# A change to a kernel

A Trainium2 kernel in raw Bass for eight cores. Each change is traced through the code before it is run; then its result is given, and at the end why.

## The inputs

From the reference program:

~~~python
kernel_name = 'mk_seq_preln_d1_jaxref_1024_e58395'
def setup_inputs(seed: int = 0):
    np.random.seed(seed)
    _w = jnp.asarray
    def _L0_attn_setup():
        import jax, jax.numpy as jnp
        import numpy as np
        DIM = 1024
        HEADS = 16
        key = jax.random.key(seed)
        k1, k2, k3, k4 = jax.random.split(key, 4)
        x = jax.random.normal(k1, (4, 4096, DIM), dtype=jnp.float32)
        W_qkv = jax.random.normal(k2, (3 * DIM, DIM), dtype=jnp.float32) * (1.0 / np.sqrt(DIM))
        W_proj = jax.random.normal(k3, (DIM, DIM), dtype=jnp.float32) * (1.0 / np.sqrt(DIM))
        b_proj = jax.random.normal(k4, (DIM,), dtype=jnp.float32) * 0.01
        return {'x': x, 'W_qkv': W_qkv, 'W_proj': W_proj, 'b_proj': b_proj}
    _L0_attn_in = _L0_attn_setup()
    def _L0_ffn_setup():
        import jax, jax.numpy as jnp
        import numpy as np
        B, S, D, O, E, K = (4, 2048, 1024, 1024, 8, 2)
        key = jax.random.key(seed)
        ks = jax.random.split(key, 5)
        scale_in = 1.0 / np.sqrt(D)
        x = jax.random.normal(ks[0], (B, S, D), dtype=jnp.float32)
        gate_w = jax.random.uniform(ks[1], (E, D), jnp.float32, -scale_in, scale_in)
        gate_b = jax.random.uniform(ks[2], (E,), jnp.float32, -scale_in, scale_in)
        expert_w = jax.random.uniform(ks[3], (E, D, O), jnp.float32, -scale_in, scale_in)
        expert_b = jax.random.uniform(ks[4], (E, O), jnp.float32, -scale_in, scale_in)
        return {'x': x, 'gate_w': gate_w, 'gate_b': gate_b, 'expert_w': expert_w, 'expert_b': expert_b}
    _L0_ffn_in = _L0_ffn_setup()
    _d = {
        "L0_attn_x": _L0_attn_in["x"],
        "L0_attn_W_qkv": _L0_attn_in["W_qkv"],
        "L0_attn_W_proj": _L0_attn_in["W_proj"],
        "L0_attn_b_proj": _L0_attn_in["b_proj"],
        "L0_ffn_gate_w": _L0_ffn_in["gate_w"],
        "L0_ffn_gate_b": _L0_ffn_in["gate_b"],
        "L0_ffn_expert_w": _L0_ffn_in["expert_w"],
        "L0_ffn_expert_b": _L0_ffn_in["expert_b"],
    }
    _x0 = _d["L0_attn_x"]
    _d["L0_attn_x"] = jax.random.normal(jax.random.fold_in(jax.random.key(seed), 1), (32, 2048, 1024), dtype=_x0.dtype)
    del _x0
    return _d
~~~

## The kernel

This version passes the check below. Parts that the changes do not touch are left out, as marked.

~~~python
import numpy as np
import concourse.bass as bass
import concourse.mybir as mybir
F32 = mybir.dt.float32
BF16 = mybir.dt.bfloat16
I32 = mybir.dt.int32
U8 = mybir.dt.uint8
AF = mybir.ActivationFunctionType
ALU = mybir.AluOpType
AX = mybir.AxisListType
SBUF_BYTES = 229376
SBUF_BASE = 16384 + 512
B, S, D, H, E, O = 4, 2048, 1024, 16, 8, 1024
N = B * S
DT, NT, NCH, TPC, CH = D // 128, S // 128, 4, 4, 512
NPAIR = H // 2
TT = B * NT
NC = TT // TPC
EPS, ZEPS = 1e-5, 1e-6
J = (N + E * 127) // 128
# ... lines 21 to 27 stand in the diff
    nc = bass.Bass("TRN2", target_bir_lowering=False,
                   dynamic_dma_scratch_size=16384)
    def dram(name, shape, dt, kind):
        return nc.dram_tensor(name, shape, dt, kind=kind).ap()
    x_d = dram("x", [N, D], F32, "ExternalInput")
    wkvT_d = dram("wkvT", [D, 2 * D], F32, "ExternalInput")
    wqT_d = dram("wqT", [D, D], F32, "ExternalInput")
    wpT_d = dram("wpT", [D, D], F32, "ExternalInput")
    bproj_d = dram("bproj", [1, D], F32, "ExternalInput")
    gwT_d = dram("gwT", [D, E], F32, "ExternalInput")
    gb_d = dram("gb", [1, E], F32, "ExternalInput")
    ew_d = dram("ew", [E, D, O], F32, "ExternalInput")
    eb_d = dram("eb", [1, E * O], F32, "ExternalInput")
# ... lines 41 to 53 stand in the diff
        return nc.alloc_sbuf_tensor_at(name, shape, dt, offset=offset).ap()
    def bump(name, shape, dt, nbytes):
        a = at(name, shape, dt, cur[0])
        cur[0] = (cur[0] + nbytes + 31) & ~31
# ... lines 58 to 76 stand in the diff
    x2 = [bump(f"x2_{i}", [128, D], F32, 4096) for i in range(NX2)]
    n2_at = cur[0]
# ... lines 79 to 85 stand in the diff
    kvT = bump("kvT", [128, D], BF16, 2048)
    ks = bump("ks", [128, D], BF16, 2048)
    cb = bump("cb_s", [128, 512], BF16, 1024)
    cf = bump("cf_s", [128, 500], F32, 2000)
    gw = bump("gw", [128, DT * E], BF16, DT * E * 2)
    gbb = bump("gbb", [128, E], F32, E * 4)
# ... lines 92 to 99 left out
    lg = bump("lg", [128, 32], F32, 128)
    ga = bump("ga", [128, 32], F32, 128)
    gm = bump("gm", [128, 16], F32, 64)
    ed = bump("ed", [128, 4], F32, 16)
    oh = [bump(f"oh{i}", [128, 64], BF16, 128) for i in range(2)]
    pre = [bump(f"pre{i}", [128, 64], BF16, 128) for i in range(2)]
    rt = bump("rt", [128, 64], F32, 256)
    rowf = bump("rowf", [128, 8], F32, 32)
    ridx = [bump(f"ridx{i}", [128, 8], I32, 32) for i in range(2)]
    ent = [bump(f"ent{i}", [128, 16], F32, 64) for i in range(2)]
    cnt = bump("cnt", [128, 16], F32, 64)
    cum = bump("cum", [128, 16], F32, 64)
    gj = bump("gj", [128, 8], F32, 32)
    ecol = bump("ecol", [128, 2], BF16, 4)
    gidx = bump("gidx", [128, 2], I32, 8)
    assert cur[0] <= SBUF_BYTES, cur[0]
    stage = [at(f"stage{i}", [128, DT * 512], F32, o)
# ... lines 117 to 132 stand in the diff
    ident, upper, ones, diag = (cb[:, i * 128:(i + 1) * 128] for i in range(4))
    base_c, tie_c, tok_c = cf[:, 0:64], cf[:, 64:72], cf[:, 72:136]
    j_c, kj_c, tri_c = cf[:, 136:137], cf[:, 137:139], cf[:, 139:203]
    identf = cf[:, 203:203 + 128]
# ... lines 137 to 149 stand in the diff
    d_z = [sem(f"d_z{i}") for i in range(NZ)]
    d_o = [sem(f"d_o{i}") for i in range(NZ)]
    p_t1, p_kv, p_out, p_q = sem("p_t1"), sem("p_kv"), sem("p_out"), sem("p_q")
    p_d, p_kt, p_45, p_t2 = sem("p_d"), sem("p_kt"), sem("p_45"), sem("p_t2")
    p_g, p_rk, p_cnt, p_er = sem("p_g"), sem("p_rk"), sem("p_cnt"), sem("p_er")
    p_tab, p_tb, p_e = sem("p_tab"), sem("p_tb"), sem("p_e")
    v_seq, v_ini, v_wkv = sem("v_seq"), sem("v_ini"), sem("v_wkv")
    v_s1, v_n1, v_t1, v_ve = sem("v_s1"), sem("v_n1"), sem("v_t1"), sem("v_ve")
    v_kz, v_kvb, v_ks, v_kvt = sem("v_kz"), sem("v_kvb"), sem("v_ks"), sem("v_kvt")
    v_mul, v_45, v_s2, v_n2 = sem("v_mul"), sem("v_45"), sem("v_s2"), sem("v_n2")
    v_lg, v_ed, v_oh, v_rk, v_ent = sem("v_lg"), sem("v_ed"), sem("v_oh"), sem("v_rk"), sem("v_ent")
    v_gi, v_off, v_tab, v_eb, v_o = sem("v_gi"), sem("v_off"), sem("v_tab"), sem("v_eb"), sem("v_o")
    a_seq, a_r1, a_sq, a_kx = sem("a_seq"), sem("a_r1"), sem("a_sq"), sem("a_kx")
    a_qx, a_ln, a_r, a_t2 = sem("a_qx"), sem("a_ln"), sem("a_r"), sem("a_t2")
    a_r2, a_ed, a_tb = sem("a_r2"), sem("a_ed"), sem("a_tb")
    g_bp = sem("g_bp")
# ... lines 166 to 175 stand in the diff
            if u >= 3:
                order01 += [("kv", u, fc) for fc in range(4)]
# ... lines 178 to 183 left out
        for ch in range(NCH - 1):
            for m in range(TPC):
                order01 += [("q", (b * 4 + ch + 1) * 8 + 2 * m + i) for i in range(2)]
                order_p(b * NT + ch * TPC + m)
                if b + 1 < B and (ch, m) == (NCH - 2, TPC - 1):
                    order7.append(("n1", (b + 1) * NT))
    for m in range(TPC):
        order_p(TT - TPC + m)
    order7 += [("n2", TT - 1), ("rk", NC - 1)]
    pos01 = {x: i for i, x in enumerate(order01)}
    pos7 = {x: i for i, x in enumerate(order7)}
    n_sq, n_ve, sq_no, ve_no = 0, 0, {}, {}
    for x in order01:
        if x[0] == "kv" and x[2] >= 2:
# ... lines 198 to 203 left out
    def pos_m(b, p, oc):
        return b * 48 + p * 2 + oc
    def pos_pj(v, oc):
        return (v // NT) * 48 + 16 + (v % NT) * 2 + oc
    def sync_program(eng):
        def load_x1(u):
            if u >= NX1:
                eng.wait_ge(v_n1, u - NX1 + 1)
            eng.dma_start(x1[u % NX1], x_d[u * 128:(u + 1) * 128, :]).then_inc(d_x1[u % NX1], 16)
        def load_x2(v):
            if v >= NX2:
                eng.wait_ge(d_st[v % NX2], 16 * (v // NX2))
            eng.dma_start(x2[v % NX2], x_d[v * 128:(v + 1) * 128, :]).then_inc(d_x2[v % NX2], 16)
        def store(v):
            eng.wait_ge(v_n2, v + 1)
            eng.dma_start(x2s[v * 128:(v + 1) * 128, :], x2[v % NX2]).then_inc(d_st[v % NX2], 16)
            eng.dma_start(ln2s[v * 128:(v + 1) * 128, :], nrm2[v % NN2]).then_inc(d_ln[v % NN2], 16)
        def p_step(v):
            if v > 0:
# ... lines 223 to 242 stand in the diff
            for t in range(NT):
                u = b * NT + t
                if 3 <= u and u + 4 < TT:
# ... lines 246 to 276 stand in the diff
            eng.tensor_tensor(x2[v % NX2], x2[v % NX2], bp_bc, op=ALU.add).then_inc(g_bp, 1)
# ... lines 278 to 284 stand in the diff
                    ent[c % 2][:, 2 * i:2 * i + 2], None).then_inc(d_sc[c % 2], 16)
# ... lines 286 to 293 stand in the diff
                    eng.dma_start(
                        scr_we[e][:, oc * DT * 512:(oc + 1) * DT * 512].rearrange("p (t n) -> p t n", t=DT),
                        ew_d[e].rearrange("(t p) n -> p t n", p=128)[
# ... lines 297 to 309 stand in the diff
            if b > 0:
                for t in range(TPC):
                    p_step((b - 1) * NT + 12 + t)
            for ch in range(NCH - 1):
                for m in range(TPC):
# ... lines 315 to 320 stand in the diff
        eng.wait_ge(v_gi, 1)
        for k in range(2):
            eng.indirect_dma_start(
                tabg[k], None, tabr,
                bass.IndirectOffsetOnAxis(ap=gidx[0:J, k:k + 1], axis=0)).then_inc(d_tg, 16)
        for i in range(NX2):
            eng.wait_ge(d_st[i], 16 * ((TT - 1 - i) // NX2 + 1))
        for i in range(NN2):
            eng.wait_ge(d_ln[i], 16 * ((TT - 1 - i) // NN2 + 1))
        eng.wait_ge(p_t2, TT)
        eng.wait_ge(v_tab, 1)
        def gather_x(j):
            if j >= NXG:
# ... lines 334 to 368 stand in the diff
    def tensor_program(eng):
        def free01(x):
# ... lines 371 to 377 left out
            return pk[i % 2]
        def free7(x):
            i = pos7[x]
            if i > 0:
                kind, n = order7[i - 1]
                eng.wait_ge({"n1": v_t1, "n2": a_t2, "kv": v_kvt, "rk": v_rk}[kind], n + 1)
        def tr1(u):
            eng.wait_ge(v_n1, u + 1)
            free7(("n1", u))
            for dt in range(DT):
                inst = eng.transpose(p7b[:, dt * 128:(dt + 1) * 128],
                                     nrm1[u % 2][:, dt * 128:(dt + 1) * 128], ident)
# ... lines 390 to 402 stand in the diff
        def outer(u):
            eng.wait_ge(a_kx, max(kx_no["kv", u, 0], kx_no["kv", u, 1]))
            eng.wait_ge(v_ve, max(ve_no["kv", u, 2], ve_no["kv", u, 3]))
            eng.wait_ge(v_kz, u // NT + 1)
# ... lines 407 to 412 left out
            inst.then_inc(p_out, 1)
        def q(i):
            f, ch = i % 8, (i // 8) % 4
            if i == 0:
                eng.wait_ge(d_w, 32)
            bank = free01(("q", i))
# ... lines 419 to 425 stand in the diff
            f, n = i % 8, i // 8
            eng.wait_ge(a_qx, i + 1)
# ... lines 428 to 449 left out
        def proj(v):
            n, m = v // 4, v % 4
            for part in (range(DT - 1), range(DT - 1, DT)):
                eng.wait_ge(v_mul, n * 8 + part[-1] + 1)
                for oc in range(2):
                    if part[0] == 0:
                        eng.wait_ge(v_45, pos_pj(v, oc) - 1)
                    for ct in part:
                        inst = eng.matmul(
                            pk[4 + oc], q_s[n % 2][:, ct * CH + m * 128:ct * CH + (m + 1) * 128],
                            mt[:, ct * D + oc * 512:ct * D + (oc + 1) * 512],
                            start=(ct == 0), stop=(ct == DT - 1))
                    if part[0] > 0:
                        inst.then_inc(p_45, 1)
        def tr2(v):
# ... lines 465 to 469 left out
            inst.then_inc(p_t2, 1)
        def gate(v):
            m = v % 4
            eng.wait_ge(a_t2, v + 1)
            if v == 0:
                eng.wait_ge(d_gw, 16)
            if m == 0 and v > 0:
                eng.wait_ge(v_lg, v // 4)
            for dt in range(DT):
                inst = eng.matmul(pk[6][:, m * E:(m + 1) * E],
                                  l2T[v % 2][:, dt * 128:(dt + 1) * 128],
                                  gw[:, dt * E:(dt + 1) * E],
                                  start=(dt == 0), stop=(dt == DT - 1))
            inst.then_inc(p_g, 1)
        def rank(c):
            eng.wait_ge(v_oh, c + 1)
# ... lines 486 to 501 stand in the diff
        for fc in range(4):
            for u in range(3):
# ... lines 504 to 508 left out
        for b in range(B):
            for t in range(NT):
# ... lines 511 to 517 left out
                    tr1(u + 1)
                kv(u, 1)
# ... lines 520 to 530 stand in the diff
            for f in range(1, 4):
                q(q0 + f)
# ... lines 533 to 547 left out
            for ch in range(NCH - 1):
                for m in range(TPC):
                    v = b * NT + ch * TPC + m
                    i = (b * 4 + ch + 1) * 8 + 2 * m
                    q(i)
# ... lines 553 to 568 stand in the diff
        eng.matmul(pk[6][:, 0:16], ones, pre[NC % 2][:, 0:16], start=True, stop=True).then_inc(p_cnt, 1)
        eng.wait_ge(v_gi, 1)
        for k in range(2):
            inst = eng.matmul(pk[6][0:1, k * J:(k + 1) * J], ecol[:, k:k + 1], ident[:, 0:J],
                              start=True, stop=True)
        inst.then_inc(p_er, 1)
        eng.wait_ge(d_tg, 32)
        eng.wait_ge(v_rk, NC)
        for k in range(2):
            pairs = tabg[k].rearrange("j (s x) -> j x s", x=2)
            for x in range(2):
                inst = eng.transpose(pk[7][:, (x * 2 + k) * J:(x * 2 + k + 1) * J],
                                     pairs[:, x, :], identf[0:J, 0:J])
        inst.then_inc(p_tab, 1)
        regs = [[eng.alloc_register(f"pe_off{s}_{i}") for i in range(8)] for s in range(2)]
        def load_regs(j):
            n = min(8, 2 * J - j)
# ... lines 586 to 588 left out
        def tile_transpose(j):
            eng.wait_ge(d_xg[j % NXG], 16 * (j // NXG + 1))
# ... lines 591 to 627 left out
    def vector_program(eng):
        seq = [0]
        def chain(inst):
            inst.then_inc(v_seq, 1)
            seq[0] += 1
            eng.wait_ge(v_seq, seq[0])
# ... lines 634 to 638 left out
        def stats1(u):
            eng.wait_ge(d_x1[u % NX1], 16 * (u // NX1 + 1))
            stats(x1[u % NX1], st1, mv1, u, v_s1)
        def norm1(u):
            eng.wait_ge(a_r1, u + 1)
            if u >= 2:
                eng.wait_ge(p_t1, u - 1)
            eng.tensor_scalar(nrm1[u % 2], x1[u % NX1], scalar1=mv1[:, (u % 4) * 2:(u % 4) * 2 + 1],
# ... lines 647 to 662 stand in the diff
            eng.wait_ge(p_kv, kv_done[x])
            if u >= 3:
                eng.wait_ge(p_out, u - 2)
            h0 = (fc - 2) * 8
            eng.tensor_copy(
                vt[u % 3].rearrange("p (h x) -> p h x", x=65)[:, h0:h0 + 8, 0:64],
                pk[pos01[x] % 2].rearrange("p (h x) -> p h x", x=64)).then_inc(v_ve, 1)
# ... lines 670 to 704 left out
        def resid(v):
            eng.wait_ge(g_bp, v + 1)
            for oc in range(2):
                eng.wait_ge(p_45, pos_pj(v, oc) + 1)
                s = x2[v % NX2][:, oc * 512:(oc + 1) * 512]
                eng.tensor_tensor(s, s, pk[4 + oc], op=ALU.add).then_inc(v_45, 1)
            eng.wait_ge(v_45, pos_pj(v, 1) + 1)
            stats(x2[v % NX2], st2, mv2, v, v_s2)
        def norm2(v):
            eng.wait_ge(a_r2, v + 1)
            if v >= NN2:
                eng.wait_ge(p_t2, v - NN2 + 1)
                eng.wait_ge(d_ln[v % NN2], 16 * (v // NN2))
# ... lines 718 to 739 stand in the diff
                chain(eng.tensor_reduce(mx, l3, axis=AX.X, op=ALU.max))
                chain(eng.tensor_tensor(g3, l3, per_e(mx), op=ALU.is_equal))
# ... lines 742 to 748 left out
            for m in range(4):
                nxt = pre[c % 2][:, (m + 1) * 16:(m + 2) * 16] if m < 3 else pre[(c + 1) % 2][:, 0:16]
                inst = eng.tensor_tensor(nxt, pre[c % 2][:, m * 16:(m + 1) * 16],
                                         oh[c % 2][:, m * 16:(m + 1) * 16], op=ALU.add)
# ... lines 753 to 778 stand in the diff
        eng.memset(kvbd, 0.0)
        eng.memset(pre[0][:, 0:16], 0.0)
# ... lines 781 to 803 left out
        for fc in (2, 3):
            for u in range(3):
                v_evac(u, fc)
        for b in range(B):
            for t in range(NT):
# ... lines 809 to 812 left out
                    evac1(u + 1)
                if t == 0:
# ... lines 815 to 826 stand in the diff
            q_mul(q0)
# ... lines 828 to 836 left out
            q_mul(q0 + 6)
# ... lines 838 to 851 stand in the diff
        chain(eng.tensor_scalar(cnt, pk[6][:, 0:16], scalar1=1.0 / 128, scalar2=127.0 / 256,
                                op0=ALU.mult, op1=ALU.add))
        chain(eng.tensor_scalar(cnt, cnt, scalar1=BIG, scalar2=None, op0=ALU.add))
        chain(eng.tensor_scalar(cnt, cnt, scalar1=BIG, scalar2=None, op0=ALU.subtract))
        sums = ga.rearrange("p (a b) -> p a b", a=4)
# ... lines 857 to 863 left out
        chain(eng.tensor_scalar(cum, cum, scalar1=j_c, scalar2=None, op0=ALU.is_le))
        chain(eng.tensor_reduce(gj[:, 0:2], cum.rearrange("p (k e) -> p k e", e=E), axis=AX.X, op=ALU.add))
        eng.tensor_copy(ecol, gj[:, 0:2])
        chain(eng.tensor_tensor(cum, cum, cnt, op=ALU.mult))
        chain(eng.tensor_reduce(gj[:, 2:4], cum.rearrange("p (k e) -> p k e", e=E), axis=AX.X, op=ALU.add))
        chain(eng.scalar_tensor_tensor(gj[:, 4:6], gj[:, 0:2], float(BLK), kj_c, op0=ALU.mult, op1=ALU.add))
# ... lines 870 to 892 stand in the diff
            for oc in range(2):
                eng.wait_ge(p_e, 2 * j + oc + 1)
                s = z[j % NZ][:, oc * 512:(oc + 1) * 512]
                inst = eng.scalar_tensor_tensor(s, pk[(j % 3) * 2 + oc], scr[:, j:j + 1], s,
                                                op0=ALU.mult, op1=ALU.add)
            inst.then_inc(v_o, 1)
# ... lines 899 to 910 left out
    def scalar_program(eng):
        seq = [0]
        sqs = [0]
        def chain(inst):
            inst.then_inc(a_seq, 1)
            seq[0] += 1
            eng.wait_ge(a_seq, seq[0])
# ... lines 918 to 941 left out
        def recip(i):
# ... lines 943 to 945 left out
            eng.activation(r_s[i % 2], pk[2 + i % 2], AF.Ln, bias=eps_s[:, 1:2]).then_inc(a_ln, 1)
            eng.wait_ge(a_ln, i + 1)
            eng.activation(r_s[i % 2], r_s[i % 2], AF.Exp, scale=-1.0).then_inc(a_r, 1)
        def evac2(v):
            eng.wait_ge(p_t2, v + 1)
# ... lines 951 to 964 stand in the diff
        for fc in range(2):
# ... lines 966 to 971 left out
        for b in range(B):
            for t in range(NT):
# ... lines 974 to 988 stand in the diff
            for f in range(4, 8):
                q_tile(q0 + f)
# ... lines 991 to 1012 stand in the diff
            eng.wait_ge(p_tb, j + 1)
            if j >= 2:
                eng.wait_ge(p_e, 2 * (j - 1))
            else:
                eng.wait_ge(p_g, TT)
# ... lines 1018 to 1025 left out
def prep_inputs(x, W_qkv, W_proj, b_proj, gate_w, gate_b, expert_w, expert_b):
# ... lines 1027 to 1037 left out
    cb = np.zeros((128, 512), np.float32)
# ... lines 1039 to 1044 left out
    cf = np.zeros((128, 500), np.float32)
# ... lines 1046 to 1055 left out
    pad = np.zeros((TROWS, 128, 2), np.float32)
    block = np.arange(TROWS) % ((E + 1) * BLK)
# ... lines 1058 to 1064 stand in the diff
def _get_program():
    if "nc" not in _NC_CACHE:
# ... lines 1067 to 1091 left out
~~~

## The check

Each version is built for the chip and then run in the instruction-level simulator with its race detector on. The run must end, and the outputs must be finite and agree with the reference within bounds. A version can fail by a data race, a semaphore race, a deadlock, NaN or inf, wrong values, a read of memory that it has not written, or a refusal by the build. The simulator fills memory that was never written with NaN and refuses most reads of bytes that still belong to an earlier tile.

## Change 1, to the kernel above

~~~diff
--- before.py
+++ after.py
@@ -21,7 +21,7 @@
 BLK = N // 128
 TROWS = 2 * (E + 1) * BLK
 SPARE = 2 * E * 128
-NX1, NX2, NN2, NXG, NZ = 3, 5, 2, 3, 5
+NX1, NX2, NN2, NXG, NZ = 3, 5, 2, 6, 9
 WE = DT * O * 2
 BIG = 8388608.0
 def build():
@@ -41,13 +41,13 @@
     cb_d = dram("cb", [128, 512], BF16, "ExternalInput")
     cf_d = dram("cf", [128, 500], F32, "ExternalInput")
     pad_d = dram("pad", [TROWS, 256], F32, "ExternalInput")
-    zero_d = dram("zero", [SPARE, D], F32, "ExternalInput")
     out_d = dram("out", [N + SPARE, D], F32, "ExternalOutput")
-    x2s = dram("x2s", [N + SPARE, D], F32, "Internal")
+    x2s = dram("x2s", [N, D], F32, "Internal")
     o1s = dram("o1s", [N + SPARE, D], F32, "Internal")
-    ln2s = dram("ln2s", [N + SPARE, D], BF16, "Internal")
+    ln2s = dram("ln2s", [N, D], BF16, "Internal")
     tab = dram("tab", [TROWS * 128, 2], F32, "Internal")
     tabr = tab.rearrange("(r s) x -> r (s x)", s=128)
+    scr_eb = dram("scr_eb", [1, E * O], BF16, "Internal")
     scr_we = [dram(f"scr_we{e}", [128, DT * O], BF16, "Internal") for e in range(E)]
     cur = [SBUF_BASE]
     def at(name, shape, dt, offset):
@@ -58,19 +58,18 @@
         return a
     a0 = cur[0]
     wkv = bump("wkv", [128, DT * 2 * D], BF16, 2 * WE)
-    lnx = bump("lnx", [128, DT * S], BF16, 2 * WE)
-    wq = bump("wq", [128, DT * D], BF16, WE)
+    wp_at = cur[0]
+    wp = bump("wp", [128, DT * D], BF16, WE)
     x1 = [bump(f"x1_{i}", [128, D], F32, 4096) for i in range(NX1)]
     nrm1 = [bump(f"nrm1_{i}", [128, D], BF16, 2048) for i in range(2)]
-    wp_at = cur[0]
-    wp = bump("wp", [128, DT * D], BF16, WE)
-    m_at = cur[0]
-    mt = bump("mt", [128, NPAIR * D], BF16, WE)
-    assert cur[0] == a0 + E * WE
-    e_at = cur[0]
+    lnx = [bump(f"lnx{i}", [128, DT * CH], BF16, WE // 2) for i in range(NCH)]
+    wq = bump("wq", [128, DT * D], BF16, WE)
     kt = [bump(f"kt{i}", [128, D], BF16, 2048) for i in range(3)]
     vt = [bump(f"vt{i}", [128, H * 65], BF16, H * 65 * 2) for i in range(3)]
     sq = [bump(f"sq{i}", [128, 512], F32, 2048) for i in range(2)]
+    assert cur[0] >= a0 + E * WE
+    m_at = cur[0]
+    mt = bump("mt", [128, NPAIR * D], BF16, WE)
     q_at = cur[0]
     q_s = [bump(f"q{i}", [128, DT * CH], BF16, 8192) for i in range(2)]
     x2_at = cur[0]
@@ -79,7 +78,6 @@
     nrm2 = [bump(f"nrm2_{i}", [128, D], BF16, 2048) for i in range(NN2)]
     l2T = [bump(f"l2T{i}", [128, D], BF16, 2048) for i in range(2)]
     r_s = [bump(f"r{i}", [128, 512], F32, 2048) for i in range(2)]
-    bp_at = cur[0]
     bp_bc = bump("bp_bc", [128, D], F32, 4096)
     s_at = cur[0]
     kvbd = bump("kvbd", [128, D], BF16, 2048)
@@ -117,16 +115,17 @@
              for i, o in enumerate((wp_at, m_at, q_at, x2_at))]
     wall = at("wall", [128, E * WE], U8, a0)
     we = [wall[:, e * WE:(e + 1) * WE].bitcast(BF16) for e in range(E)]
-    eb8 = at("eb8", [128, E * O * 4], U8, e_at)
-    ebb = eb8.bitcast(F32)
-    assert e_at + E * O * 4 <= x2_at
-    z = [at(f"z{i}", [128, D], F32, x2_at + i * 4096) for i in range(NZ)]
+    eb8 = at("eb8", [128, E * O * 2], U8, m_at)
+    ebb = eb8.bitcast(BF16)
+    z = [at(f"z{i}", [128, D], F32, x2_at + i * 4096 if i < NX2 else q_at + (i - NX2) * 4096)
+         for i in range(NZ)]
     xg = [at(f"xg{i}", [128, D], BF16, n2_at + i * 2048) for i in range(NXG)]
     xT = [at(f"xT{i}", [128, D], BF16, n2_at + (NXG + i) * 2048) for i in range(2)]
-    assert n2_at + (NXG + 2) * 2048 <= bp_at
+    assert n2_at + (NXG + 2) * 2048 <= s_at
     tabg = [at(f"tabg{k}", [J, 256], F32, s_at + k * 1024) for k in range(2)]
     idxt = at("idxt", [128, 2 * J], I32, s_at + 2048)
     scr = at("scr", [128, 2 * J], F32, s_at + 2048 + 576)
+    idxg = at("idxg", [128, 2 * J], I32, s_at + 2048 + 1152)
     woff = at("woff", [1, 2 * J], I32, s_at + 4096)
     boff = at("boff", [1, 2 * J], I32, s_at + 4096 + 576)
     erow = at("erow", [1, 2 * J], F32, s_at + 4096 + 1152)
@@ -137,13 +136,13 @@
     pk = [nc.alloc_psum_tensor(f"pk{i}", [128, 512], F32).ap() for i in range(8)]
     p6b, p7b = pk[6].bitcast(BF16), pk[7].bitcast(BF16)
     sem = nc.alloc_semaphore
-    d_c, d_stg = sem("d_c"), [sem(f"d_stg{i}") for i in range(4)]
+    d_cb, d_cf, d_stg = sem("d_cb"), sem("d_cf"), [sem(f"d_stg{i}") for i in range(8)]
     d_x1 = [sem(f"d_x1_{i}") for i in range(NX1)]
     d_x2 = [sem(f"d_x2_{i}") for i in range(NX2)]
     d_st = [sem(f"d_st{i}") for i in range(NX2)]
     d_ln = [sem(f"d_ln{i}") for i in range(NN2)]
     d_pre, d_we, d_eb = sem("d_pre"), sem("d_we"), sem("d_eb")
-    d_w, d_gw, d_cast = sem("d_w"), sem("d_gw"), sem("d_cast")
+    d_w, d_gw, d_cast, d_ecast = sem("d_w"), sem("d_gw"), sem("d_cast"), sem("d_ecast")
     d_sc = [sem("d_sc0"), sem("d_sc1")]
     d_tg = sem("d_tg")
     d_xg = [sem(f"d_xg{i}") for i in range(NXG)]
@@ -166,10 +165,10 @@
     order01 = [("kv", u, fc) for fc in range(4) for u in range(3)]
     order7 = [("n1", 0), ("n1", 1), ("n1", 2), ("n1", 3)]
     def order_p(v):
+        if v >= 7 and v % 4 == 3:
+            order7.append(("rk", (v - 7) // 4))
         if v > 0:
             order7.append(("n2", v - 1))
-        if v >= 6 and v % 4 == 2:
-            order7.append(("rk", (v - 6) // 4))
     for b in range(B):
         for t in range(NT):
             u = b * NT + t
@@ -223,20 +222,18 @@
                 store(v - 1)
             if v + 3 < TT:
                 load_x2(v + 3)
-        eng.dma_start(cb, cb_d).then_inc(d_c, 16)
         load_x1(0)
         for fc in range(4):
-            eng.dma_start(stage[fc].rearrange("p (t n) -> p t n", t=DT),
-                          wkvT_d.rearrange("(t p) n -> p t n", p=128)[
-                              :, :, fc * 512:(fc + 1) * 512]).then_inc(d_stg[fc], 16)
-            if fc < 2:
-                load_x1(fc + 1)
-        eng.dma_start(cf, cf_d).then_inc(d_c, 16)
-        eng.dma_start(bp_bc, bproj_d.partition_broadcast(128)).then_inc(d_c, 16)
-        eng.dma_start(gbb, gb_d.partition_broadcast(128)).then_inc(d_c, 16)
+            for h in range(2):
+                eng.dma_start(
+                    stage[fc][:, h * 2048:(h + 1) * 2048].rearrange("p (t n) -> p t n", t=4),
+                    wkvT_d.rearrange("(t p) n -> p t n", p=128)[
+                        :, h * 4:h * 4 + 4, fc * 512:(fc + 1) * 512]).then_inc(d_stg[fc * 2 + h], 16)
+                if fc == 0:
+                    load_x1(h + 1)
         for u in range(3, 7):
             load_x1(u)
-        eng.wait_ge(v_wkv, 4)
+        eng.wait_ge(v_wkv, 8)
         for v in range(3):
             load_x2(v)
         for b in range(B):
@@ -246,31 +243,18 @@
                     load_x1(u + 4)
                 if u == 8:
                     eng.dma_start(tabr, pad_d).then_inc(d_pre, 16)
-                    eng.dma_start(x2s[N:N + SPARE, :], zero_d).then_inc(d_pre, 16)
-                    eng.dma_start(o1s[N:N + SPARE, :], zero_d).then_inc(d_pre, 16)
-                    eng.dma_start(ln2s[N:N + SPARE, :],
-                                  zero_d.bitcast(BF16)[:, 0:D]).then_inc(d_pre, 16)
                 if b > 0 and t < TPC:
                     p_step((b - 1) * NT + 12 + t)
-            if b == B - 1:
-                eng.wait_ge(p_kv, 4 * TT)
-                eng.wait_ge(p_t1, TT)
-                eng.wait_ge(d_cast, 32 * E)
-                for e in (0, 1, 5):
-                    eng.dma_start(we[e], scr_we[e]).then_inc(d_we, 16)
             for ch in range(NCH - 1):
                 for m in range(TPC):
                     p_step(b * NT + ch * TPC + m)
-        eng.wait_ge(p_q, 32 * B)
-        for e in (2, 3, 4):
-            eng.dma_start(we[e], scr_we[e]).then_inc(d_we, 16)
         for m in range(TPC):
             p_step(TT - TPC + m)
+        store(TT - 1)
         eng.wait_ge(p_45, 48 * B)
-        for e in (6, 7):
-            eng.dma_start(we[e], scr_we[e]).then_inc(d_we, 16)
-        store(TT - 1)
-        eng.dma_start(ebb, eb_d.partition_broadcast(128)).then_inc(d_eb, 16)
+        eng.wait_ge(d_ecast, 16)
+        eng.wait_ge(v_tab, 1)
+        eng.dma_start(ebb, scr_eb.partition_broadcast(128)).then_inc(d_eb, 16)
     def gpsimd_program(eng):
         def add_bias(v):
             eng.wait_ge(d_x2[v % NX2], 16 * (v // NX2 + 1))
@@ -278,7 +262,7 @@
         def scatter(c):
             eng.wait_ge(v_ent, c + 1)
             if c == 0:
-                eng.wait_ge(d_pre, 64)
+                eng.wait_ge(d_pre, 16)
             for i in range(8):
                 eng.indirect_dma_start(
                     tab, bass.IndirectOffsetOnAxis(ap=ridx[c % 2][:, i:i + 1], axis=0),
@@ -286,8 +270,8 @@
         def p_step(v):
             if v + 2 < TT:
                 add_bias(v + 2)
-            if v >= 6 and v % 4 == 2:
-                scatter((v - 6) // 4)
+            if v >= 8 and v % 4 == 0:
+                scatter((v - 8) // 4)
             if v % 4 == 1 and v // 4 < E:
                 e = v // 4
                 for oc in range(2):
@@ -297,13 +281,14 @@
                             :, :, oc * 512:(oc + 1) * 512]).then_inc(d_cast, 16)
         eng.dma_start(gw.rearrange("p (t n) -> p t n", t=DT),
                       gwT_d.rearrange("(t p) n -> p t n", p=128)).then_inc(d_gw, 16)
-        eng.wait_ge(d_stg[3], 16)
+        eng.wait_ge(d_stg[7], 16)
         eng.dma_start(wq.rearrange("p (t n) -> p t n", t=DT),
                       wqT_d.rearrange("(t p) n -> p t n", p=128)).then_inc(d_w, 16)
-        eng.wait_ge(v_wkv, 4)
+        eng.wait_ge(v_wkv, 8)
         eng.dma_start(wp.rearrange("p (t n) -> p t n", t=DT),
                       wpT_d.rearrange("(t p) n -> p t n", p=128)).then_inc(d_w, 16)
-        eng.wait_ge(d_c, 64)
+        eng.dma_start(scr_eb, eb_d).then_inc(d_ecast, 16)
+        eng.wait_ge(d_cf, 48)
         add_bias(0)
         add_bias(1)
         for b in range(B):
@@ -315,6 +300,7 @@
                     p_step(b * NT + ch * TPC + m)
         for m in range(TPC):
             p_step(TT - TPC + m)
+        scatter(NC - 2)
         scatter(NC - 1)
         eng.wait_ge(d_sc[0], 16 * 8 * NC // 2)
         eng.wait_ge(d_sc[1], 16 * 8 * NC // 2)
@@ -334,35 +320,36 @@
                 eng.wait_ge(p_tb, j - NXG + 1)
             eng.indirect_dma_start(
                 xg[j % NXG], None, ln2s,
-                bass.IndirectOffsetOnAxis(ap=idxt[:, j:j + 1], axis=0)).then_inc(d_xg[j % NXG], 16)
+                bass.IndirectOffsetOnAxis(ap=idxg[:, j:j + 1], axis=0)).then_inc(d_xg[j % NXG], 16)
         def gather_z(j):
             if j >= NZ:
                 eng.wait_ge(d_o[j % NZ], 16 * (j // NZ))
             eng.indirect_dma_start(
-                z[j % NZ], None, x2s if j < J else o1s,
-                bass.IndirectOffsetOnAxis(ap=idxt[:, j:j + 1], axis=0)).then_inc(d_z[j % NZ], 16)
+                z[j % NZ], None, x2s if j < J else o1s[0:N, :],
+                bass.IndirectOffsetOnAxis(ap=idxg[:, j:j + 1], axis=0)).then_inc(d_z[j % NZ], 16)
         def put(j):
             eng.wait_ge(v_o, j + 1)
             eng.indirect_dma_start(
                 o1s if j < J else out_d,
                 bass.IndirectOffsetOnAxis(ap=idxt[:, j:j + 1], axis=0),
                 z[j % NZ], None).then_inc(d_o[j % NZ], 16)
-        for j in range(2 * J):
-            if j != J:
-                gather_x(j)
-            if j == J:
-                for i in range(NZ):
-                    eng.wait_ge(d_o[i], 16 * ((J - 1 - i) // NZ + 1))
+        for j in range(J):
+            gather_x(j)
             gather_z(j)
-            if j == J - 1:
-                put(j - 3)
-                gather_x(J)
-                put(j - 2)
-                put(j - 1)
-                put(j)
-            elif j >= J + 3 or 3 <= j < J:
-                put(j - 3)
-        for j in range(2 * J - 3, 2 * J):
+            if j >= 5:
+                put(j - 5)
+        for i in range(5):
+            gather_x(J + i)
+            put(J - 5 + i)
+        for i in range(NZ):
+            eng.wait_ge(d_o[i], 16 * ((J - 1 - i) // NZ + 1))
+        for i in range(5):
+            gather_z(J + i)
+        for j in range(J + 5, 2 * J):
+            gather_x(j)
+            gather_z(j)
+            put(j - 5)
+        for j in range(2 * J - 5, 2 * J):
             put(j)
         for i in range(NZ):
             eng.wait_ge(d_o[i], 16 * ((2 * J - 1 - i) // NZ + 1))
@@ -390,13 +377,13 @@
             inst.then_inc(p_t1, 1)
         def kv(u, fc):
             eng.wait_ge(v_t1, u + 1)
-            if u < 3:
-                eng.wait_ge(v_wkv, fc + 1)
             bank = free01(("kv", u, fc))
-            t = u % NT
+            ch, m = u % NT // TPC, u % TPC
             for dt in range(DT):
+                if u < 3 and dt % 4 == 0:
+                    eng.wait_ge(v_wkv, fc * 2 + dt // 4 + 1)
                 inst = eng.matmul(
-                    bank, lnx[:, dt * S + t * 128:dt * S + (t + 1) * 128],
+                    bank, lnx[ch][:, dt * CH + m * 128:dt * CH + (m + 1) * 128],
                     wkv[:, dt * 2 * D + fc * 512:dt * 2 * D + (fc + 1) * 512],
                     start=(dt == 0), stop=(dt == DT - 1))
             inst.then_inc(p_kv, 1)
@@ -419,7 +406,7 @@
             for dt in range(DT):
                 inst = eng.matmul(
                     bank, wq[:, dt * D + f * 128:dt * D + (f + 1) * 128],
-                    lnx[:, dt * S + ch * CH:dt * S + (ch + 1) * CH],
+                    lnx[ch][:, dt * CH:(dt + 1) * CH],
                     start=(dt == 0), stop=(dt == DT - 1))
             inst.then_inc(p_q, 1)
         def den(i):
@@ -486,16 +473,15 @@
             free7(("rk", c))
             eng.matmul(pk[7][:, 0:64], upper, oh[c % 2], start=True, stop=False)
             eng.matmul(pk[7][:, 0:64], ones, pre[c % 2], start=False, stop=True).then_inc(p_rk, 1)
-        def p_front(v):
+        def p_step(v):
+            proj(v)
+            if v >= 7 and v % 4 == 3:
+                rank((v - 7) // 4)
             if v > 0:
                 tr2(v - 1)
-        def p_back(v):
-            proj(v)
-            if v >= 6 and v % 4 == 2:
-                rank((v - 6) // 4)
             if v >= 2:
                 gate(v - 2)
-        eng.wait_ge(d_c, 64)
+        eng.wait_ge(d_cb, 16)
         tr1(0)
         tr1(1)
         tr1(2)
@@ -520,11 +506,9 @@
                 if t > 0:
                     outer(u - 1)
                 kv(u, 2)
-                if over:
-                    p_front(v)
                 kv(u, 3)
                 if over:
-                    p_back(v)
+                    p_step(v)
             q0 = b * 32
             q(q0)
             outer(b * NT + NT - 1)
@@ -553,16 +537,14 @@
                     den(i - 1)
                     q(i + 1)
                     den(i)
-                    p_front(v)
-                    p_back(v)
+                    p_step(v)
                     if b + 1 < B and (ch, m) == (NCH - 2, TPC - 1):
                         tr1((b + 1) * NT)
             den(b * 32 + 31)
         for m in range(TPC):
-            p_front(TT - TPC + m)
-            p_back(TT - TPC + m)
+            p_step(TT - TPC + m)
+        gate(TT - 2)
         tr2(TT - 1)
-        gate(TT - 2)
         gate(TT - 1)
         rank(NC - 1)
         eng.wait_ge(v_lg, NC)
@@ -647,16 +629,20 @@
                               scalar2=rs1[:, u % 4:u % 4 + 1], op0=ALU.subtract,
                               op1=ALU.mult).then_inc(v_n1, 1)
         def cast(fc):
-            eng.wait_ge(d_stg[fc], 16)
-            eng.tensor_copy(wkv.rearrange("p (t n) -> p t n", t=DT)[:, :, fc * 512:(fc + 1) * 512],
-                            stage[fc].rearrange("p (t n) -> p t n", t=DT)).then_inc(v_wkv, 1)
+            for h in range(2):
+                eng.wait_ge(d_stg[fc * 2 + h], 16)
+                eng.tensor_copy(
+                    wkv.rearrange("p (t n) -> p t n", t=DT)[:, h * 4:h * 4 + 4, fc * 512:(fc + 1) * 512],
+                    stage[fc][:, h * 2048:(h + 1) * 2048].rearrange("p (t n) -> p t n", t=4)
+                ).then_inc(v_wkv, 1)
         def evac1(u):
             t = u % NT
             eng.wait_ge(p_t1, u + 1)
             if t == 0 and u > 0:
                 eng.wait_ge(p_q, 32 * (u // NT))
             eng.tensor_copy(
-                lnx.rearrange("p (dt s) -> p dt s", dt=DT)[:, :, t * 128:(t + 1) * 128],
+                lnx[t // TPC].rearrange("p (dt s) -> p dt s", dt=DT)[
+                    :, :, t % TPC * 128:(t % TPC + 1) * 128],
                 p7b.rearrange("p (dt n) -> p dt n", n=128)).then_inc(v_t1, 1)
         def v_evac(u, fc):
             x = ("kv", u, fc)
@@ -718,22 +704,23 @@
             eng.tensor_scalar(nrm2[v % NN2], x2[v % NX2], scalar1=mv2[:, (v % 4) * 2:(v % 4) * 2 + 1],
                               scalar2=rs2[:, v % 4:v % 4 + 1], op0=ALU.subtract,
                               op1=ALU.mult).then_inc(v_n2, 1)
+        def logits(c):
+            eng.wait_ge(p_g, 4 * (c + 1))
+            if c == 0:
+                eng.wait_ge(d_cf, 48)
+            eng.tensor_tensor(lg.rearrange("p (m e) -> p m e", e=E),
+                              pk[6][:, 0:32].rearrange("p (m e) -> p m e", e=E),
+                              gbb.unsqueeze(1).broadcast_to([128, 4, E]),
+                              op=ALU.add).then_inc(v_lg, 1)
         def choose(c):
             l3 = lg.rearrange("p (m e) -> p m e", e=E)
             g3 = ga.rearrange("p (m e) -> p m e", e=E)
             o4 = oh[c % 2].rearrange("p (m k e) -> p m k e", k=2, e=E)
-            e4 = ent[c % 2].rearrange("p (m k x) -> p m k x", k=2, x=2)
             tie = tie_c.unsqueeze(1).broadcast_to([128, 4, E])
             m1, m2, c1 = gm[:, 0:4], gm[:, 4:8], gm[:, 8:12]
             def per_e(ap):
                 return ap.unsqueeze(2).broadcast_to([128, 4, E])
-            eng.wait_ge(p_g, 4 * (c + 1))
-            eng.tensor_tensor(l3, pk[6][:, 0:32].rearrange("p (m e) -> p m e", e=E),
-                              gbb.unsqueeze(1).broadcast_to([128, 4, E]),
-                              op=ALU.add).then_inc(v_lg, 1)
             eng.wait_ge(v_lg, c + 1)
-            if c >= 2:
-                eng.wait_ge(d_sc[c % 2], 16 * 8 * (c // 2))
             if c >= 1:
                 eng.wait_ge(p_rk, c)
             for k, mx in ((0, m1), (1, m2)):
@@ -753,26 +740,33 @@
                 if m < 3:
                     chain(inst)
             inst.then_inc(v_oh, 1)
+        def place(c):
+            e4 = ent[c % 2].rearrange("p (m k x) -> p m k x", k=2, x=2)
+            c1 = gm[:, 8:12]
+            if c >= 2:
+                eng.wait_ge(d_sc[c % 2], 16 * 8 * (c // 2))
             eng.tensor_copy(e4[:, :, :, 0], tok_c[:, 4 * c:4 * c + 4].unsqueeze(2).broadcast_to([128, 4, 2]))
             eng.wait_ge(a_ed, c + 1)
             chain(eng.tensor_scalar(c1, ed, scalar1=1.0, scalar2=None, op0=ALU.add))
             chain(eng.reciprocal(c1, c1))
             eng.tensor_copy(e4[:, :, 0, 1], c1)
             eng.tensor_tensor(e4[:, :, 1, 1], c1, ed, op=ALU.mult)
-        def place(c):
             eng.wait_ge(p_rk, c + 1)
             eng.tensor_tensor(rt, pk[7][:, 0:64], base_c, op=ALU.add).then_inc(v_rk, 1)
             eng.wait_ge(v_rk, c + 1)
             chain(eng.tensor_tensor(rt, rt, oh[c % 2], op=ALU.mult))
             chain(eng.tensor_reduce(rowf, rt.rearrange("p (x e) -> p x e", e=E), axis=AX.X, op=ALU.add))
             eng.tensor_copy(ridx[c % 2], rowf).then_inc(v_ent, 1)
-        def p_tail(v):
+        def p_first(v):
+            if v >= 5 and v % 4 == 1:
+                logits((v - 5) // 4)
             resid(v)
             norm2(v)
-            if v >= 6 and v % 4 == 2:
-                place((v - 6) // 4)
+        def p_last(v):
             if v >= 5 and v % 4 == 1:
                 choose((v - 5) // 4)
+            if v >= 7 and v % 4 == 3:
+                place((v - 7) // 4)
         kv_done = {x: i + 1 for i, x in enumerate(y for y in order01 if y[0] == "kv")}
         for i in range(3):
             eng.memset(vt[i].rearrange("p (h x) -> p h x", x=65)[:, :, 64:65], 1.0)
@@ -815,12 +809,14 @@
                     zero_kv(b)
                 if u + 2 < TT:
                     norm1(u + 2)
+                if b > 0 and t <= TPC:
+                    p_first((b - 1) * NT + 11 + t)
                 if u + 3 < TT:
                     stats1(u + 3)
                 v_evac(u, 2)
                 v_evac(u, 3)
-                if b > 0 and t < TPC:
-                    p_tail((b - 1) * NT + 12 + t)
+                if b > 0 and t <= TPC:
+                    p_last((b - 1) * NT + 11 + t)
             q0 = b * 32
             kv_evac(b)
             m_evac(b, 0)
@@ -838,14 +834,20 @@
             for ch in range(NCH - 1):
                 for m in range(TPC):
                     i = (b * 4 + ch + 1) * 8 + 2 * m
+                    v = b * NT + ch * TPC + m
+                    if (ch, m) != (0, 0):
+                        p_first(v - 1)
                     q_mul(i - 1)
                     q_mul(i)
-                    p_tail(b * NT + ch * TPC + m)
+                    if (ch, m) != (0, 0):
+                        p_last(v - 1)
                     if b + 1 < B and (ch, m) == (NCH - 2, TPC - 1):
                         evac1((b + 1) * NT)
             q_mul(b * 32 + 31)
-        for m in range(TPC):
-            p_tail(TT - TPC + m)
+        for m in range(TPC + 1):
+            p_first(TT - TPC - 1 + m)
+            p_last(TT - TPC - 1 + m)
+        logits(NC - 1)
         choose(NC - 1)
         place(NC - 1)
         eng.wait_ge(p_cnt, 1)
@@ -870,23 +872,24 @@
         eng.tensor_tensor(gidx, gj[:, 4:6], gj[:, 2:4], op=ALU.subtract).then_inc(v_gi, 1)
         eng.wait_ge(p_er, 1)
         chain(eng.tensor_scalar(erow, pk[6][0:1, 0:2 * J], scalar1=float(E - 1), scalar2=None, op0=ALU.min))
-        eng.tensor_scalar(boff, erow, scalar1=float(O * 4), scalar2=None, op0=ALU.mult)
+        eng.tensor_scalar(boff, erow, scalar1=float(O * 2), scalar2=None, op0=ALU.mult)
         eng.tensor_scalar(woff, erow, scalar1=float(WE), scalar2=None, op0=ALU.mult).then_inc(v_off, 1)
         eng.wait_ge(p_tab, 1)
         eng.tensor_copy(idxt, pk[7][:, 0:2 * J])
+        eng.tensor_scalar(idxg, pk[7][:, 0:2 * J], scalar1=float(N - 1), scalar2=None, op0=ALU.min)
         eng.tensor_copy(scr, pk[7][:, 2 * J:4 * J]).then_inc(v_tab, 1)
         regs = [eng.alloc_register(f"dve_off{i}") for i in range(8)]
         def bias(j):
             if j % 8 == 0:
                 n = min(8, 2 * J - j)
                 eng.load(regs[0:n], boff[0:1, j:j + n])
-            off = eng.snap(regs[j % 8], min_val=0, max_val=(E - 1) * O * 4,
-                           guaranteed_mod_val=0, out_of_modulus=O * 4)
+            off = eng.snap(regs[j % 8], min_val=0, max_val=(E - 1) * O * 2,
+                           guaranteed_mod_val=0, out_of_modulus=O * 2)
             eng.wait_ge(d_z[j % NZ], 16 * (j // NZ + 1))
-            eng.scalar_tensor_tensor(z[j % NZ], eb8[:, bass.ds(off, O * 4)].bitcast(F32),
+            eng.scalar_tensor_tensor(z[j % NZ], eb8[:, bass.ds(off, O * 2)].bitcast(BF16),
                                      scr[:, j:j + 1], z[j % NZ],
                                      op0=ALU.mult, op1=ALU.add).then_inc(v_eb, 1)
-            for value in (off + e_at, off):
+            for value in (off + m_at, off):
                 eng.free_register(eng.get_value_cache().lookup(value).val)
         def add_expert(j):
             eng.wait_ge(v_eb, j + 1)
@@ -951,14 +954,19 @@
             if v >= 2:
                 eng.wait_ge(p_g, v - 1)
             eng.copy(l2T[v % 2], p7b).then_inc(a_t2, 1)
-        def p_tail(v):
+        def rstd2(v):
             rstd(mv2, rs2, v, v_s2, a_r2)
-            if v >= 5 and v % 4 == 1:
-                score((v - 5) // 4)
+        def load_experts(which):
+            for e in which:
+                eng.dma_start(we[e], scr_we[e]).then_inc(d_we, 16)
         def score(c):
             eng.wait_ge(v_ed, c + 1)
             eng.activation(ed, ed, AF.Exp).then_inc(a_ed, 1)
         kv_done = {x: i + 1 for i, x in enumerate(y for y in order01 if y[0] == "kv")}
+        eng.dma_start(cb, cb_d).then_inc(d_cb, 16)
+        eng.dma_start(cf, cf_d).then_inc(d_cf, 16)
+        eng.dma_start(bp_bc, bproj_d.partition_broadcast(128)).then_inc(d_cf, 16)
+        eng.dma_start(gbb, gb_d.partition_broadcast(128)).then_inc(d_cf, 16)
         eng.wait_ge(v_ini, 1)
         for u in range(3):
             rstd1(u)
@@ -974,15 +982,23 @@
                 u = b * NT + t
                 if u < 3:
                     continue
+                v = (b - 1) * NT + 12 + t
                 k_tile(u, 0)
+                if b > 0 and t <= TPC:
+                    rstd2(v - 1)
                 k_tile(u, 1)
                 if u + 3 < TT:
                     rstd1(u + 3)
+                if b > 0 and t <= TPC and (v - 1) % 4 == 2:
+                    score((v - 7) // 4)
                 if b > 0 and t < TPC:
-                    v = (b - 1) * NT + 12 + t
                     evac2(v - 1)
-                    p_tail(v)
             q0 = b * 32
+            if b == B - 1:
+                eng.wait_ge(p_kv, 4 * TT)
+                eng.wait_ge(p_t1, TT)
+                eng.wait_ge(d_cast, 32 * E)
+                load_experts((0, 1, 3))
             for f in range(4):
                 q_tile(q0 + f)
             recip(q0)
@@ -991,22 +1007,34 @@
                 recip(q0 + f - 3)
             recip(q0 + 5)
             recip(q0 + 6)
+            if b == B - 1:
+                eng.wait_ge(p_45, pos_m(b, NPAIR - 1, 1) + 1)
+                load_experts((2,))
             for ch in range(NCH - 1):
                 for m in range(TPC):
                     v = b * NT + ch * TPC + m
                     i = (b * 4 + ch + 1) * 8 + 2 * m
                     q_tile(i)
+                    if (ch, m) != (0, 0):
+                        rstd2(v - 1)
                     recip(i - 1)
+                    if (ch, m) != (0, 0) and (v - 1) % 4 == 2 and v >= 7:
+                        score((v - 7) // 4)
                     q_tile(i + 1)
                     recip(i)
                     if v > 0:
                         evac2(v - 1)
-                    p_tail(v)
+                if b == B - 1 and ch == 0:
+                    load_experts((4,))
             recip(b * 32 + 31)
+        load_experts((5, 6, 7))
         for m in range(TPC):
             v = TT - TPC + m
+            rstd2(v - 1)
+            if (v - 1) % 4 == 2:
+                score((v - 7) // 4)
             evac2(v - 1)
-            p_tail(v)
+        rstd2(TT - 1)
         evac2(TT - 1)
         score(NC - 1)
         for j in range(2 * J):
@@ -1058,7 +1086,6 @@
     spare = np.where(block // BLK < E, block // BLK, E + block % BLK % E)
     pad[:, :, 0] = N + spare[:, None] * 128 + np.arange(128)[None, :]
     m["pad"] = pad.reshape(TROWS, 256)
-    m["zero"] = np.zeros((SPARE, D), np.float32)
     return m
 from concourse.bass_utils import run_bass_kernel_spmd
 _NC_CACHE = {}
~~~

### Trace

1. Hunks in order.
 - Constants: NXG 3 to 6, NZ 5 to 9.
 - DRAM: `zero` is dropped, `x2s` and `ln2s` shrink to N rows, `scr_eb` is new.
 - SBUF: wp, x1, nrm1, lnx (now four tiles), wq, kt, vt, sq and mt move; ebb becomes bf16 at `m_at`; z, xg and xT are re-placed; `idxg` is new.
 - Semaphores: `d_c` splits into `d_cb` and `d_cf`; `d_stg` has eight entries; `d_ecast` is new.
 - `order_p`: rk is listed at v % 4 == 3, ahead of n2 (PSUM bank 7).
 - Sync: half-stage loads; expert loads leave this queue.
 - GpSimd: scatter at v % 4 == 0; gather lag 5 with `idxg`.
 - Tensor: half waits on `v_wkv`; one `p_step` with proj, rank, tr2, gate.
 - Vector: `logits` is split from `choose`; the tail becomes `p_first` and `p_last`, called with v-1; `place` at v % 4 == 3.
 - Scalar: constant loads, `rstd2(v - 1)`, score, `load_experts`.

2. Layout, offsets from a0, with WE = 16384. wkv 0, wp 32768, x1 49152, nrm1 61440, lnx 65536, wq 98304, kt 114688, vt 120832, sq 126976 at 2080 bytes per vt tile (vt takes 6240, so sq starts at 127072 and ends at 131168). The assert against 131072 holds, and `m_at` = 131168 lies past we[7]. xg takes 6 * 2048 = 12288, which is nrm2, l2T and r_s; xT takes bp_bc and ends exactly at `s_at`. J = 71, so `idxg` takes 568 bytes from s_at+3200 and ends at 3768, below woff at 4096. No overlap appears.

3. Are experts loaded over live data? (0, 1, 3) cover wkv, x1 and nrm1, guarded by `eng.wait_ge(p_kv, 4 * TT)` and `eng.wait_ge(p_t1, TT)`. Expert 2 is wp, guarded by p_45 at 144+15+1 = 160, past the last M product. Expert 4 is lnx0 and lnx1, after chunk 1's last q_tile. Experts 5 to 7 follow recip(127). The q_tile and recip waits are in lines left out; nothing printed opposes them.

4. Half staging: kv for u < 3 waits `fc * 2 + dt // 4 + 1`, so dt 0 of fc 0 waits for 1, dt 4 for 2, and dt 4 of fc 3 for 8. `cast` increments in that order, so this closes.

5. Constants: cb is guarded by `d_cb` 16 on TensorE. gbb and cf are first read in `logits(0)`, after `eng.wait_ge(d_cf, 48)`; three DMAs share that semaphore, but only the full count is waited for.

6. Spare rows: `idxg` is min(index, 8191), so gathers stay inside N rows. The puts still use `idxt`, with spare rows of their own in `o1s` and `out_d`.

7. Gather loop: gather_z(9) needs put(0), issued at j = 5. gather_x(6) needs p_tb 1. At the phase change gather_x(71) to gather_x(75) need p_tb 66 to 70, all among tiles already gathered. These counts close.

8. The bank 7 order now. `order_p(6)` appends ("n2", 5). `order_p(7)` appends ("rk", 0), then ("n2", 6). The tensor side matches: `p_step(7)` is proj(7), rank(0), tr2(6), gate(5). The body of tr2 is left out, but ("n2", v) is its entry in `order7`, bank 7 being the one evac2 copies from. `free7` for ("n2", 6) looks at the entry before it, ("rk", 0), and waits `v_rk` >= 1.

9. Who raises `v_rk` to 1? Only `place(0)`: `eng.tensor_tensor(rt, pk[7][:, 0:64], base_c, op=ALU.add).then_inc(v_rk, 1)`. `place((v - 7) // 4)` is in `p_last(v)` at v = 7. In the chunk loop of batch 0 the calls are `p_first(v - 1)`, two q_mul, then `p_last(v - 1)`, so `p_last(7)` runs in the iteration v = 8 (ch 2, m 0), after `p_first(7)`.

10. Can VectorE get through `p_first(7)` with TensorE held at tr2(6)? resid(7) needs proj(7), issued ahead of tr2(6), so it finishes. norm2(7) then has `eng.wait_ge(a_r2, v + 1)`, that is a_r2 >= 8. That increment belongs to `rstd2(7)`.

11. When does ScalarE issue `rstd2(7)`? The chunk loop has `rstd2(v - 1)`, so it is in the iteration v = 8. The iteration v = 7 ends with `evac2(v - 1)` = evac2(6), whose first line is `eng.wait_ge(p_t2, v + 1)`, that is p_t2 >= 7. The seventh increment of p_t2 is tr2(6).

12. The circle: tr2(6) on TensorE waits v_rk 1; place(0) on VectorE stands behind norm2(7); norm2(7) waits a_r2 8; rstd2(7) on ScalarE stands behind evac2(6); evac2(6) waits p_t2 7, which is tr2(6).

13. Could another link break it? Between `p_first(7)` and `p_last(7)` VectorE must also do q_mul for i-1 and i with i = (2+1)*8 = 24. These need the den of iteration v = 8, which TensorE issues only after `p_step(7)`. So a second circle closes without ScalarE's order. The Trainium skill says that ScalarE and VectorE queues are strict FIFO and that matmuls keep program order, so no engine steps past its wait.

14. In the old order rk followed ("n2", v - 1) and `place` ran in VectorE's same step, so TensorE met the `v_rk` wait only in a later step. Moving rk ahead of n2 while `place` slid one step later made the circle. An earlier stop is not seen: for v < 7 no rk entry exists, choose(0) runs in `p_last(5)`, and rank(0) gets its v_oh.

15. Forecast: every schedule reaches tr2(6) in batch 0 with the circle of steps 12 and 13 closed, long before gathers or expert loads matter. Nothing else examined fails. The run is expected to stop in a deadlock; the one soft spot is the left-out body of tr2.

Verdict before the run: it deadlocks (chance of passing: 4 in 100).

### Result

The version deadlocked.

~~~text
DeadlockException: Deadlock detected!
simulate(): machine quiescent with 5 timeline(s) still parked — deadlock:
  Core 0: ACT waits for PE, PE waits for DVE, DVE waits for ACT.
  Core 0: ACT is stuck at I-25486 (EventSemaphore, just before kernel.py:956): p_t2 (Sem166) is 6 and must be >= 7. PE I-4086 (Matmult, kernel.py:455) would add 1, but comes 8 instructions after I-4078, where PE is stuck; 57 more instructions would add to it.
  Core 0: PE is stuck at I-4078 (EventSemaphore, just before kernel.py:455): v_rk (Sem192) is 0 and must be >= 1. DVE I-20609 (TensorTensor, kernel.py:755) would add 1, but comes 19 instructions after I-20590, where DVE is stuck; 15 more instructions would add to it.
  Core 0: DVE is stuck at I-20590 (EventSemaphore, just before kernel.py:704): a_r2 (Sem207) is 7 and must be >= 8. ACT I-25497 (Activation, kernel.py:925) would add 1, but comes 11 instructions after I-25486, where ACT is stuck; 56 more instructions would add to it.
  Core 0: SP is stuck at I-231 (EventSemaphore, just before kernel.py:218): v_n2 (Sem188) is 7 and must be >= 8. DVE I-20593 (TensorScalarPtr, kernel.py:704) would add 1, but comes 3 instructions after I-20590, where DVE is stuck; 56 more instructions would add to it.
  Core 0: PL is stuck at I-635 (EventSemaphore, just before kernel.py:267): v_ent (Sem193) is 0 and must be >= 1. DVE I-20615 (TensorCopy, kernel.py:759) would add 1, but comes 25 instructions after I-20590, where DVE is stuck; 15 more instructions would add to it.
~~~

## Trying a fix

Step 12 found this circle: p_t2 is 6 of 7 (ACT, evac2(6)), v_rk 0 of 1 (PE, tr2(6)), a_r2 7 of 8 (DVE, norm2(7)). place must run one VectorE step earlier, in p_last(6), beside rank(0); this also precedes the next evac1 at v = 15.

~~~diff
--- before.py
+++ after.py
@@ -766,6 +766,6 @@
             if v >= 5 and v % 4 == 1:
                 choose((v - 5) // 4)
-            if v >= 7 and v % 4 == 3:
-                place((v - 7) // 4)
+            if v >= 6 and v % 4 == 2:
+                place((v - 6) // 4)
         kv_done = {x: i + 1 for i, x in enumerate(y for y in order01 if y[0] == "kv")}
         for i in range(3):
~~~

place(0) now precedes norm2(7). It needs proj(7), fed by resid(6), then rank(0), and score(0), which ScalarE issues before evac2(6). The overlap at v = 15 and the tail at v = 63 close likewise, and place(14) still precedes choose(15). The new risk is a fault that the deadlock hid, in the moved buffers, the clamped gathers or the expert loads, whose left-out waits cannot be checked. Chance of passing: 85 in 100.

The patched version passed the check.

The check reports no deadlock, so moving `place` one VectorE step earlier cures the fault and leaves `rank` ahead of tr2, as the change wanted. The pass also bears out the expert loads and gathers that the forecast doubted, in the simulator alone, since the patched version was not run on a chip. VectorE now meets its waits for the rank and the score one step sooner. The version passed with no other line changed.

## Why change 1 failed

Each engine issues in its program order, so a count that stands behind a wait that is never met never comes. The rule rests on the code and the message. Before the change, `free7` had TensorE meet the rank's wait only in the step after VectorE's `place`.

A chip would hang too (not run): these are real semaphore waits, and the Trainium skill's page on debugging hangs names unsatisfiable semaphore waits as a usual cause.

The trace in hindsight. Steps 8 to 12 decided it and hold; the message stops the three engines where step 12 puts them.

The recount of `m_at` (131168), p_45 at 160, J = 71 and the gather waits agrees. Step 2 first puts sq at 126976, a slip that its own parenthesis corrects to 127072. Step 5 is wrong about cf: the printed `logits(0)` reads gbb but not cf, whose printed reads on VectorE come later, behind the same `d_cf` wait, so its conclusion stands.

The second circle of step 13 rests on the left-out body of `q_mul`; VectorE stopped before it, so the failing run does not test it. Steps 3 and 8 also lean on left-out bodies. The result settles step 8's: the Matmult that adds to `p_t2` is the one behind the `v_rk` wait. The expert loads and gathers of steps 3 and 7 were not reached in the failing run; the patched version ran them and passed.

To carry over. When the order in which a shared buffer is used changes, or a wait or an increment moves to another step, follow each new or moved wait to the instruction that increments it, and list every wait ahead of that increment on its own engine until the chain ends or returns.
